# VectorE start-up order: per-tile peaks and scales interleaved with the fp16 weight splits of a pipelined gated graph network kernel

A Trainium2 kernel in raw Bass, reviewed for correctness before it was run.

## The reference

~~~python
import numpy as np
import jax
import jax.numpy as jnp
def _softmax(x, axis=-1):
    return jax.nn.softmax(x, axis=axis)
def _gelu(x):
    return jax.nn.gelu(x, approximate=True)
def _silu(x):
    return jax.nn.silu(x)
def _sigmoid(x):
    return jax.nn.sigmoid(x)
def _layernorm(x, axis=-1, eps=1e-05):
    m = jnp.mean(x, axis=axis, keepdims=True)
    v = jnp.var(x, axis=axis, keepdims=True)
    return (x - m) / jnp.sqrt(v + eps)
def _scatter_add(tgt, idx, src, axis=0):
    return tgt.at[idx].add(src)
def _segment_sum(src, seg, n):
    return jax.ops.segment_sum(src, seg, n)
kernel_name = 'mk_adj_resnorm_d1_adj_r2_4123bd'
def setup_inputs(seed: int=0):
    np.random.seed(seed)
    _w = jnp.asarray
    def _rec_inputs():
        import jax
        import jax.numpy as jnp
        _gk = jax.random.key(seed)
        x = 7.22e-05 + 1 * jax.random.normal(jax.random.fold_in(_gk, 1), (64, 128, 128), jnp.float32)
        _w = (1.0 + jnp.arange(128, dtype=jnp.float32)) ** (-0.5)
        _w = _w / _w.mean()
        _pij = jnp.clip(0.015625 * _w[:, None] * _w[None, :], 0.0, 1.0)
        _a = jax.random.uniform(jax.random.fold_in(_gk, 2), (64, 128, 128)) < _pij
        _af = _a.astype(jnp.float32)
        adj = _af
        _nm = jnp.ones((64, 128), dtype=bool)
        nodemask = jnp.where(_nm, 1.0, 0.0).astype(jnp.float32)
        return (x, adj, nodemask)
    x, adj, nodemask = _rec_inputs()
    def _L0_gnn_setup():
        import jax, jax.numpy as jnp
        import numpy as np
        B, N, D, C, L = (64, 256, 128, 128, 5)
        EDGE_P = 0.02
        def _gru_cell(m, h, w_ih, w_hh, b_ih, b_hh):
            gi = m @ w_ih.T + b_ih
            gh = h @ w_hh.T + b_hh
            i_r, i_z, i_n = jnp.split(gi, 3, axis=-1)
            h_r, h_z, h_n = jnp.split(gh, 3, axis=-1)
            r = jax.nn.sigmoid(i_r + h_r)
            z = jax.nn.sigmoid(i_z + h_z)
            n = jnp.tanh(i_n + r * h_n)
            return (1.0 - z) * n + z * h
        key = jax.random.key(seed)
        ks = jax.random.split(key, 8)
        x = jax.random.normal(ks[0], (B, N, D), dtype=jnp.float32)
        adj = (jax.random.uniform(ks[1], (B, N, N)) < EDGE_P).astype(jnp.float32)
        mask = jnp.ones((B, N), dtype=jnp.float32)
        s = 1.0 / np.sqrt(C).astype(np.float32)
        weight = jax.random.uniform(ks[2], (L, C, C), minval=-s, maxval=s, dtype=jnp.float32)
        w_ih = jax.random.uniform(ks[3], (3 * C, C), minval=-s, maxval=s, dtype=jnp.float32)
        w_hh = jax.random.uniform(ks[4], (3 * C, C), minval=-s, maxval=s, dtype=jnp.float32)
        b_ih = jax.random.uniform(ks[5], (3 * C,), minval=-s, maxval=s, dtype=jnp.float32)
        b_hh = jax.random.uniform(ks[6], (3 * C,), minval=-s, maxval=s, dtype=jnp.float32)
        return dict(x=x, adj=adj, mask=mask, weight=weight, w_ih=w_ih, w_hh=w_hh, b_ih=b_ih, b_hh=b_hh)
    _L0_gnn_all = _L0_gnn_setup()
    _L0_gnn_in = {k: v for k, v in _L0_gnn_all.items() if k in ('weight', 'w_ih', 'w_hh', 'b_ih', 'b_hh')}
    del _L0_gnn_all
    return {'x': x, 'adj': adj, 'nodemask': nodemask, 'L0_gnn_weight': _L0_gnn_in['weight'], 'L0_gnn_w_ih': _L0_gnn_in['w_ih'], 'L0_gnn_w_hh': _L0_gnn_in['w_hh'], 'L0_gnn_b_ih': _L0_gnn_in['b_ih'], 'L0_gnn_b_hh': _L0_gnn_in['b_hh']}
def reference(x, adj, nodemask, L0_gnn_weight, L0_gnn_w_ih, L0_gnn_w_hh, L0_gnn_b_ih, L0_gnn_b_hh):
    import jax
    import jax.numpy as jnp
    def _L0_gnn_ref(x, adj, mask, weight, w_ih, w_hh, b_ih, b_hh):
        import jax, jax.numpy as jnp
        import numpy as np
        B, N, D, C, L = (64, 256, 128, 128, 5)
        EDGE_P = 0.02
        def _gru_cell(m, h, w_ih, w_hh, b_ih, b_hh):
            gi = m @ w_ih.T + b_ih
            gh = h @ w_hh.T + b_hh
            i_r, i_z, i_n = jnp.split(gi, 3, axis=-1)
            h_r, h_z, h_n = jnp.split(gh, 3, axis=-1)
            r = jax.nn.sigmoid(i_r + h_r)
            z = jax.nn.sigmoid(i_z + h_z)
            n = jnp.tanh(i_n + r * h_n)
            return (1.0 - z) * n + z * h
        A = (adj != 0).astype(x.dtype)
        h = x
        for l in range(weight.shape[0]):
            m = jnp.einsum('bnd,de->bne', h, weight[l])
            agg = jnp.einsum('bij,bid->bjd', A, m)
            h = _gru_cell(agg, h, w_ih, w_hh, b_ih, b_hh)
        return h * mask[..., None]
    x = _layernorm(x + _L0_gnn_ref(x, adj, nodemask, L0_gnn_weight, L0_gnn_w_ih, L0_gnn_w_hh, L0_gnn_b_ih, L0_gnn_b_hh), axis=-1)
    return x
_drawn_inputs = setup_inputs
def setup_inputs(seed=0):
    import zlib
    import numpy as np
    out = dict(_drawn_inputs(seed))
    spreads = {}
    factors = {}
    for name, (base, spread) in spreads.items():
        noise = np.random.default_rng([zlib.crc32(name.encode()), seed]).standard_normal(out[name].shape)
        drawn = base * np.exp(spread * noise) if base else spread * noise
        out[name] = jnp.asarray(drawn.astype(out[name].dtype))
    for name, factor in factors.items():
        out[name] = (out[name] * factor).astype(out[name].dtype)
    return out
~~~

## The kernel before

This version deadlocked:

~~~text
DeadlockException: Deadlock detected!
simulate(): machine quiescent with 17 timeline(s) still parked — deadlock:
  core 0 I-1361: parked on SemWait { wait: SyncWait { sync_type: semaphore, id: 146, ant_name: Some("s_scale"), wait_mode: sem_ge_imm, wait_value: Some(10), wait_reg: None }, receive_overhead_ns: 8 }
  core 0 I-1364: parked on DeviceAcquire { device: Engine { engine: Activation, component: WAIT_STAGE }, role: OTHER, parts: DeviceParts { mask: 65535, mode: 0 } }
  core 0 I-1925: parked on SemWait { wait: SyncWait { sync_type: semaphore, id: 123, ant_name: Some("s_whi"), wait_mode: sem_ge_imm, wait_value: Some(4), wait_reg: None }, receive_overhead_ns: 7 }
  core 0 I-1927: parked on DeviceAcquire { device: Engine { engine: DVE, component: WAIT_STAGE }, role: OTHER, parts: DeviceParts { mask: 65535, mode: 0 } }
  core 0 I-2702: parked on SemWait { wait: SyncWait { sync_type: semaphore, id: 134, ant_name: Some("s_hhi"), wait_mode: sem_ge_imm, wait_value: Some(10), wait_reg: None }, receive_overhead_ns: 35 }
  core 0 I-2704: parked on DeviceAcquire { device: Engine { engine: Pool, component: WAIT_STAGE }, role: OTHER, parts: DeviceParts { mask: 65535, mode: 0 } }
  core 0 I-2706: parked on DeviceAcquire { device: Engine { engine: Pool, component: WAIT_STAGE }, role: OTHER, parts: DeviceParts { mask: 65535, mode: 0 } }
  core 0 I-2708: parked on DeviceAcquire { device: Engine { engine: Pool, component: WAIT_STAGE }, role: OTHER, parts: DeviceParts { mask: 65535, mode: 0 } }
[cut]
~~~

~~~python
import concourse.bass as bass
from concourse import mybir
from contextlib import ExitStack
def gated_graph_layers(
    nc: bass.Bass,
    x: bass.AP,
    xT: bass.AP,
    adj: bass.AP,
    maskT: bass.AP,
    weightT: bass.AP,
    w_ihT: bass.AP,
    w_hhT: bass.AP,
    b_ihT: bass.AP,
    b_hhT: bass.AP,
    out: bass.AP,
):
    fp32 = mybir.dt.float32
    fp16 = mybir.dt.float16
    i32 = mybir.dt.int32
    u32 = mybir.dt.uint32
    ALU = mybir.AluOpType
    ACT = mybir.ActivationFunctionType
    AX = mybir.AxisListType
    RMAX = bass.bass_isa.ReduceOp.max
    ds = bass.ds
    GRAPHS, N, C = x.shape
    LAYERS = weightT.shape[0]
    GATES = 3
    PER_TILE = 4
    W = PER_TILE * N
    TILES = 4
    GROUPS = GRAPHS // (PER_TILE * TILES)
    STEPS = LAYERS * TILES
    LAST = LAYERS - 1
    PAD = TILES
    LN_EPS = 1e-5
    GR, GZ, GN = 0, 1, 2
    EXP_ONE = float(1 << 23)
    TOP = 14
    PREP = STEPS - TILES - 5
    NORM = TILES + 4
    STORE = NORM + 2
    RELOAD = 3
    LEAD = 2 * TILES
    def after(base, step):
        return base + (step + 1 + LEAD)
    def after_tile(group, t):
        return group * TILES + (t + 1 + LEAD)
    def layer(step):
        return (step % STEPS) // TILES
    ctx = ExitStack()
    with ctx:
        def sb(name, shape, dt=fp32):
            return ctx.enter_context(nc.sbuf_tensor(name, shape, dt))
        def ps(name):
            return ctx.enter_context(nc.psum_tensor(name, [128, W], fp32))
        def sem(name):
            return ctx.enter_context(nc.semaphore(name))
        wT_sb = sb("wT_sb", [128, LAYERS, C])
        wih_sb = sb("wih_sb", [128, GATES * C])
        whh_sb = sb("whh_sb", [128, GATES * C])
        bih_sb = sb("bih_sb", [128, GATES])
        bhh_sb = sb("bhh_sb", [128, GATES])
        bias_rz = sb("bias_rz", [128, 2])
        whh_hi = sb("whh_hi", [128, GATES * C], fp16)
        whh_lo = sb("whh_lo", [128, GATES * C], fp16)
        u_hi = [sb(f"u_hi{l}", [128, GATES * C], fp16) for l in range(LAYERS)]
        u_lo = [sb(f"u_lo{l}", [128, GATES * C], fp16) for l in range(LAYERS)]
        ident = sb("ident", [128, 128])
        w_peak = sb("w_peak", [128, 3])
        w_peaks = sb("w_peaks", [128, 3])
        w_bound = sb("w_bound", [128, 1])
        w_exp = sb("w_exp", [128, 1], i32)
        omega = sb("omega", [128, 1])
        omega_u = sb("omega_u", [128, 1])
        w_cols = sb("w_cols", [128, 2])
        nodes = sb("nodes", [128, (PAD + GROUPS * TILES) * W])
        mask_sb = sb("mask_sb", [128, PAD * PER_TILE + GRAPHS + PAD * PER_TILE])
        xT_sb = [sb(f"xT_sb{t}", [128, W + 1]) for t in range(TILES)]
        adj_sb = [sb(f"adj_sb{t}", [128, W]) for t in range(TILES)]
        A = [sb(f"A{t}", [128, W], fp16) for t in range(TILES)]
        NEG, SIG, BHN, INV, OUT, MSK = 0, 1, 2, 3, 4, 5
        next_scale = [sb(f"next_scale{t}", [128, MSK + PER_TILE]) for t in range(TILES)]
        scale = [sb(f"scale{t}", [128, MSK + PER_TILE]) for t in range(TILES)]
        peak = [sb(f"peak{t}", [128, 1]) for t in range(TILES)]
        peaks = [sb(f"peaks{t}", [128, 1]) for t in range(TILES)]
        exps = sb("exps", [128, 1], i32)
        hT = [sb(f"hT{t}", [128, W]) for t in range(TILES)]
        h_parts = [sb(f"h_parts{t}", [128, 2 * W], fp16) for t in range(TILES)]
        h_nodes = [sb(f"h_nodes{t}", [128, 2 * W], fp16) for t in range(TILES)]
        total = [sb(f"total{t}", [128, W]) for t in range(TILES)]
        g_hi = [sb(f"g_hi{i}", [128, W], fp16) for i in range(2)]
        g_lo = [sb(f"g_lo{i}", [128, W], fp16) for i in range(2)]
        r_sb = [sb(f"r_sb{i}", [128, W]) for i in range(2)]
        z_sb = [sb(f"z_sb{i}", [128, W]) for i in range(2)]
        n_sb = [sb(f"n_sb{i}", [128, W]) for i in range(2)]
        t_sb = [sb(f"t_sb{i}", [128, W]) for i in range(2)]
        u_sb = [sb(f"u_sb{i}", [128, W]) for i in range(2)]
        d_sb = [sb(f"d_sb{i}", [128, W]) for i in range(2)]
        e_sb = [sb(f"e_sb{i}", [128, W]) for i in range(2)]
        COLS = TILES * PER_TILE
        stats = sb("stats", [128, COLS, 6])
        mean_sum = sb("mean_sum", [128, COLS])
        mean_gap = sb("mean_gap", [128, COLS])
        square_sum = sb("square_sum", [128, COLS])
        var_eps = sb("var_eps", [128, COLS])
        half_bits = sb("half_bits", [128, COLS], u32)
        rstd = sb("rstd", [128, COLS])
        newton = sb("newton", [128, COLS])
        shift = sb("shift", [128, COLS])
        P_hn, P_r, P_in, P_z = ps("P_hn"), ps("P_r"), ps("P_in"), ps("P_z")
        P_agg = [ps("P_agg0"), ps("P_agg1")]
        P_T = ps("P_T")
        P_w = ps("P_w")
        fold_bank = [P_w, P_T, P_hn, P_in, P_z]
        s_weights = sem("s_weights")
        s_load = [sem(f"s_load{t}") for t in range(TILES)]
        s_stored = [sem(f"s_stored{t}") for t in range(TILES)]
        s_node = [sem(f"s_node{t}") for t in range(TILES)]
        s_fill, s_ident, s_zeroed, s_bias, s_consts = sem("s_fill"), sem("s_ident"), sem("s_zeroed"), sem("s_bias"), sem("s_consts")
        s_fold, s_wpeak, s_wpeaks, s_wchain, s_omega = sem("s_fold"), sem("s_wpeak"), sem("s_wpeaks"), sem("s_wchain"), sem("s_omega")
        s_whi, s_wlo = sem("s_whi"), sem("s_wlo")
        s_hn, s_r, s_in, s_z, s_agg = sem("s_hn"), sem("s_r"), sem("s_in"), sem("s_z"), sem("s_agg")
        s_rsig, s_zsig, s_ntanh, s_ghi, s_hhi = sem("s_rsig"), sem("s_zsig"), sem("s_ntanh"), sem("s_ghi"), sem("s_hhi")
        s_t, s_u, s_d, s_h, s_glo = sem("s_t"), sem("s_u"), sem("s_d"), sem("s_h"), sem("s_glo")
        s_e, s_hlo = sem("s_e"), sem("s_hlo")
        s_A, s_peak, s_peaks, s_schain, s_scale, s_start, s_live = (
            sem("s_A"), sem("s_peak"), sem("s_peaks"), sem("s_schain"), sem("s_scale"), sem("s_start"), sem("s_live"))
        s_T, s_unscaled, s_total, s_stats, s_norm = sem("s_T"), sem("s_unscaled"), sem("s_total"), sem("s_stats"), sem("s_norm")
        s_chain, s_rstd = sem("s_chain"), sem("s_rstd")
        def node_cols(tile):
            return ds((tile + PAD) * W, W)
        def gate(ap, g):
            return ap[:, g * C:(g + 1) * C]
        def graph(ap, b):
            return ap[:, b * N:(b + 1) * N]
        def hi(ap):
            return ap[:, 0:W]
        def lo(ap):
            return ap[:, W:2 * W]
        def column(ap, c):
            return ap[:, c:c + 1]
        block = ctx.enter_context(nc.Block())
        @block.sync
        def _(sp):
            def load_tile(group, t):
                g0 = group * (TILES * PER_TILE) + t * PER_TILE
                sp.dma_start(xT_sb[t][:, 0:W].rearrange("c (b n) -> c b n", b=PER_TILE),
                             xT[ds(g0, PER_TILE), :, :].rearrange("b c n -> c b n")).then_inc(s_load[t], 16)
                sp.dma_start(adj_sb[t][:, :].rearrange("i (b j) -> i b j", b=PER_TILE),
                             adj[ds(g0, PER_TILE), :, :].rearrange("b i j -> i b j")).then_inc(s_load[t], 16)
                sp.dma_start(nodes[:, node_cols(group * TILES + t)].rearrange("n (b c) -> n b c", b=PER_TILE),
                             x[ds(g0, PER_TILE), :, :].rearrange("b n c -> n b c")).then_inc(s_load[t], 16)
            def reload_tile(group, t):
                sp.wait_ge(s_d, after(group * STEPS, t))
                load_tile(group + 1, t)
            def store_tile(group, t):
                sp.wait_ge(s_norm, after_tile(group, t))
                g0 = group * (TILES * PER_TILE) + t * PER_TILE
                sp.dma_start(out[ds(g0, PER_TILE), :, :].rearrange("b n c -> n b c"),
                             total[t][:, :].rearrange("n (b c) -> n b c", b=PER_TILE)).then_inc(s_stored[t], 16)
            def to_nodes(base, step):
                t = step % TILES
                sp.wait_ge(s_hlo, after(base, step))
                sp.nop(nofuse=True)
                sp.dma_start_transpose(h_nodes[t][:, :].rearrange("n (b c) -> n b c", b=2 * PER_TILE),
                                       h_parts[t][:, :]).then_inc(s_node[t], 16)
            def group_slots(g, first=False, last=False):
                for k in range(STEPS):
                    to_nodes(g * STEPS, k + TILES - 1)
                    if RELOAD <= k < RELOAD + TILES and not last:
                        reload_tile(g, k - RELOAD)
                    if STORE <= k < STORE + TILES and not first:
                        store_tile(g - 1, k - STORE)
            for t in range(TILES):
                sp.sem_inc(s_stored[t], 32)
            sp.dma_start(wih_sb[:, :], w_ihT).then_inc(s_weights, 16)
            sp.dma_start(wT_sb[:, :, :], weightT.rearrange("l e d -> e l d")).then_inc(s_weights, 16)
            sp.dma_start(whh_sb[:, :], w_hhT).then_inc(s_weights, 16)
            sp.dma_start(bih_sb[:, :], b_ihT).then_inc(s_weights, 16)
            sp.dma_start(bhh_sb[:, :], b_hhT).then_inc(s_weights, 16)
            sp.dma_start(mask_sb[:, PAD * PER_TILE:PAD * PER_TILE + GRAPHS], maskT).then_inc(s_weights, 16)
            for t in range(TILES):
                load_tile(0, t)
            for step in range(TILES - 1):
                to_nodes(0, step)
            group_slots(0, first=True)
            with sp.Fori(1, GROUPS - 1) as g:
                group_slots(g)
            for t in range(TILES):
                sp.wait_ge(s_load[t], 48 * GROUPS)
                sp.sem_inc(s_load[t], 48)
            group_slots(GROUPS - 1, last=True)
            for t in range(TILES):
                store_tile(GROUPS - 1, t)
            for t in range(TILES):
                sp.wait_ge(s_stored[t], 16 * (GROUPS + 2))
        @block.tensor
        def _(pe):
            def three_pass(bank, w_hi, w_lo, m_hi, m_lo, first, last):
                nc.tensor.matmul(bank[:, :], w_hi, m_hi, start=first, stop=False)
                nc.tensor.matmul(bank[:, :], w_hi, m_lo, start=False, stop=False)
                return nc.tensor.matmul(bank[:, :], w_lo, m_hi, start=False, stop=last)
            def aggregate(base, group, step):
                t = step % TILES
                pe.wait_ge(s_node[t], (group * LAYERS + (layer(step) + 1)) * 16)
                if layer(step) == 0:
                    pe.wait_ge(s_A, after_tile(group, t))
                pe.wait_ge(s_glo, after(base, step - 2))
                for b in range(PER_TILE):
                    nc.tensor.matmul(graph(P_agg[step % 2], b), graph(hi(h_nodes[t]), b), graph(A[t], b),
                                     start=True, stop=False)
                    mm = nc.tensor.matmul(graph(P_agg[step % 2], b), graph(lo(h_nodes[t]), b), graph(A[t], b),
                                          start=False, stop=True)
                mm.then_inc(s_agg, 1)
            def transpose(base, group, step):
                t = step % TILES
                pe.wait_ge(s_h, after(base, step))
                pe.wait_ge(s_unscaled, after_tile(group, t - 1))
                for b in range(PER_TILE):
                    mm = nc.tensor.transpose(graph(P_T, b), graph(hT[t], b), ident[:, :])
                mm.then_inc(s_T, 1)
            def slot(base, group, k):
                t, i, l = k % TILES, k % 2, layer(k)
                h = hi(h_parts[t]), lo(h_parts[t])
                g = g_hi[i][:, :], g_lo[i][:, :]
                pe.wait_ge(s_hlo, after(base, k))
                pe.wait_ge(s_rsig, after(base, k - 1))
                three_pass(P_r, gate(whh_hi, GR), gate(whh_lo, GR), *h, True, False)
                pe.wait_ge(s_glo, after(base, k))
                three_pass(P_r, gate(u_hi[l], GR), gate(u_lo[l], GR), *g, False, True).then_inc(s_r, 1)
                pe.wait_ge(s_t, after(base, k - 1))
                three_pass(P_hn, gate(whh_hi, GN), gate(whh_lo, GN), *h, True, True).then_inc(s_hn, 1)
                aggregate(base, group + (k + 1) // STEPS, k + 1)
                pe.wait_ge(s_u, after(base, k - 1))
                three_pass(P_in, gate(u_hi[l], GN), gate(u_lo[l], GN), *g, True, True).then_inc(s_in, 1)
                if layer(k - 2) == LAST:
                    transpose(base, group + (k - 2) // STEPS, k - 2)
                pe.wait_ge(s_zsig, after(base, k - 1))
                three_pass(P_z, gate(whh_hi, GZ), gate(whh_lo, GZ), *h, True, False)
                three_pass(P_z, gate(u_hi[l], GZ), gate(u_lo[l], GZ), *g, False, True).then_inc(s_z, 1)
            for s in (s_hn, s_r, s_in, s_z, s_agg):
                pe.sem_inc(s, LEAD)
            pe.sem_inc(s_T, LEAD - 2)
            pe.wait_ge(s_weights, 96)
            for l in range(LAYERS):
                nc.tensor.matmul(fold_bank[l][:, 0:GATES * C], wT_sb[:, l, :], wih_sb[:, :],
                                 start=True, stop=True).then_inc(s_fold, 1)
            aggregate(0, 0, 0)
            pe.wait_ge(s_wlo, LAYERS + 1)
            pe.wait_ge(s_ident, 1)
            with pe.Fori(0, GROUPS) as g:
                for k in range(STEPS):
                    slot(g * STEPS, g, k)
            end = GROUPS * STEPS
            transpose(end, GROUPS - 1, -2)
            transpose(end, GROUPS - 1, -1)
        @block.scalar
        def _(act):
            def z_gate(base, step):
                act.wait_ge(s_z, after(base, step))
                act.wait_ge(s_e, after(base, step - 2))
                nc.scalar.activation(z_sb[step % 2][:, :], P_z[:, :], ACT.Sigmoid, bias=column(bias_rz, 1),
                                     scale=column(scale[step % TILES], OUT)).then_inc(s_zsig, 1)
            def r_gate(base, group, step):
                if layer(step) == 0:
                    act.wait_ge(s_live, after_tile(group, step % TILES))
                act.wait_ge(s_r, after(base, step))
                act.wait_ge(s_t, after(base, step - 2))
                nc.scalar.activation(r_sb[step % 2][:, :], P_r[:, :], ACT.Sigmoid, bias=column(bias_rz, 0),
                                     scale=column(scale[step % TILES], OUT)).then_inc(s_rsig, 1)
            def n_gate(base, step):
                act.wait_ge(s_u, after(base, step))
                act.wait_ge(s_h, after(base, step - 2))
                nc.scalar.activation(n_sb[step % 2][:, :], u_sb[step % 2][:, :], ACT.Tanh, bias=column(bih_sb, GN),
                                     scale=column(scale[step % TILES], OUT)).then_inc(s_ntanh, 1)
            def aggregate_high(base, step):
                act.wait_ge(s_agg, after(base, step))
                act.wait_ge(s_z, after(base, step - 2))
                nc.scalar.copy(g_hi[step % 2][:, :], P_agg[step % 2][:, :]).then_inc(s_ghi, 1)
            def scaled_start(group, t):
                act.wait_ge(s_load[t], group * 48 + 48)
                act.wait_ge(s_scale, after_tile(group, t))
                nc.scalar.activation(xT_sb[t][:, 0:W], xT_sb[t][:, 0:W], ACT.Copy,
                                     scale=column(next_scale[t], SIG)).then_inc(s_start, 1)
            def state_high(base, group, step):
                t = step % TILES
                act.wait_ge(s_z, after(base, step - TILES))
                if layer(step) == 0:
                    act.wait_ge(s_start, after_tile(group, t))
                    src = xT_sb[t]
                else:
                    act.wait_ge(s_h, after(base, step - TILES))
                    src = hT[t]
                act.wait_ge(s_agg, after(base, step - TILES))
                nc.scalar.copy(hi(h_parts[t]), src[:, 0:W]).then_inc(s_hhi, 1)
            def unscale(group, t):
                act.wait_ge(s_stored[t], group * 16 + 32)
                act.wait_ge(s_T, after_tile(group, t))
                for b in range(PER_TILE):
                    ins = nc.scalar.activation(graph(total[t], b), graph(P_T, b), ACT.Copy,
                                               scale=column(scale[t], MSK + b))
                ins.then_inc(s_unscaled, 1)
            for s in (s_rsig, s_ntanh, s_ghi, s_hhi, s_start):
                act.sem_inc(s, LEAD)
            act.sem_inc(s_zsig, LEAD - 1)
            act.sem_inc(s_unscaled, LEAD - 2)
            act.wait_ge(s_zeroed, 1)
            scaled_start(0, 0)
            state_high(0, 0, 0)
            act.wait_ge(s_omega, 1)
            nc.scalar.activation(whh_hi[:, :], whh_sb[:, :], ACT.Copy, scale=omega[:, :]).then_inc(s_whi, 1)
            for l in range(LAYERS):
                act.wait_ge(s_fold, l + 1)
                nc.scalar.activation(u_hi[l][:, :], fold_bank[l][:, 0:GATES * C], ACT.Copy,
                                     scale=omega_u[:, :]).then_inc(s_whi, 1)
                if 0 < l < TILES - 1:
                    scaled_start(0, l)
                    state_high(0, 0, l)
            for t in range(TILES - 1, TILES):
                scaled_start(0, t)
            act.wait_ge(s_bias, 1)
            aggregate_high(0, 0)
            act.wait_ge(s_wlo, LAYERS + 1)
            with act.Fori(0, GROUPS) as g:
                base = g * STEPS
                for k in range(STEPS):
                    z_gate(base, k - 1)
                    r_gate(base, g, k)
                    aggregate_high(base, k + 1)
                    state_high(base, g + (k + TILES - 1) // STEPS, k + TILES - 1)
                    if PREP + 3 <= k < PREP + 3 + TILES:
                        scaled_start(g + 1, k - PREP - 3)
                    if layer(k - 2) == LAST:
                        unscale(g + (k - 2) // STEPS, (k - 2) % TILES)
                    n_gate(base, k)
            z_gate(GROUPS * STEPS, -1)
            for t in range(TILES - 2, TILES):
                unscale(GROUPS - 1, t)
        @block.vector
        def _(dve):
            def keep_minus(base, step):
                t, i = step % TILES, step % 2
                src = xT_sb[t] if layer(step) == 0 else hT[t]
                dve.wait_ge(s_ntanh, after(base, step))
                dve.wait_ge(s_e, after(base, step - 2))
                nc.vector.scalar_tensor_tensor(out=d_sb[i][:, :], in0=n_sb[i][:, :], scalar=column(scale[t], NEG),
                                               in1=src[:, 0:W], op0=ALU.mult, op1=ALU.add).then_inc(s_d, 1)
            def new_state(base, group, step):
                t, i = step % TILES, step % 2
                dve.wait_ge(s_e, after(base, step))
                dve.wait_ge(s_hlo, after(base, step))
                if layer(step) == 0:
                    dve.wait_ge(s_T, after_tile(group + step // STEPS - 1, t))
                nc.vector.scalar_tensor_tensor(out=hT[t][:, :], in0=n_sb[i][:, :], scalar=column(scale[t], SIG),
                                               in1=e_sb[i][:, :], op0=ALU.mult, op1=ALU.add).then_inc(s_h, 1)
            def reset_hidden(base, group, step):
                i = step % 2
                if layer(step) == 0:
                    dve.wait_ge(s_live, after_tile(group, step % TILES))
                dve.wait_ge(s_hn, after(base, step))
                dve.wait_ge(s_rsig, after(base, step))
                nc.vector.scalar_tensor_tensor(out=t_sb[i][:, :], in0=P_hn[:, :], scalar=column(scale[step % TILES], BHN),
                                               in1=r_sb[i][:, :], op0=ALU.add, op1=ALU.mult).then_inc(s_t, 1)
            def candidate(base, step):
                i = step % 2
                dve.wait_ge(s_in, after(base, step))
                dve.wait_ge(s_t, after(base, step))
                dve.wait_ge(s_ntanh, after(base, step - 2))
                nc.vector.tensor_tensor(u_sb[i][:, :], P_in[:, :], t_sb[i][:, :], ALU.add).then_inc(s_u, 1)
            def aggregate_low(base, step):
                i = step % 2
                dve.wait_ge(s_ghi, after(base, step))
                nc.vector.tensor_tensor(g_lo[i][:, :], P_agg[i][:, :], g_hi[i][:, :], ALU.subtract).then_inc(s_glo, 1)
            def adjacency(base, group, t, step):
                dve.wait_ge(s_load[t], group * 48 + 48)
                dve.wait_ge(s_agg, after(base, step - TILES))
                nc.vector.tensor_scalar(A[t][:, :], adj_sb[t][:, :], 0.0, 1.0 / N, ALU.not_equal, ALU.mult).then_inc(s_A, 1)
            def largest(group, t):
                dve.wait_ge(s_load[t], group * 48 + 48)
                dve.wait_ge(s_peaks, after_tile(group - 1, t))
                nc.vector.tensor_reduce(peak[t][:, :], xT_sb[t][:, :], AX.X, ALU.max,
                                        apply_absolute_value=True).then_inc(s_peak, 1)
            SCALES = 2
            def tile_scales(group, t):
                tile, s = group * TILES + t, next_scale[t]
                def chained(ins, done):
                    ins.then_inc(s_schain, 1)
                    dve.wait_ge(s_schain, tile * SCALES + done)
                dve.wait_ge(s_peaks, after_tile(group, t))
                dve.wait_ge(s_live, after_tile(group - 1, t))
                chained(nc.vector.tensor_scalar(exps[:, :], peaks[t][:, :].bitcast(i32), 1.0 / EXP_ONE, None, ALU.mult), 1)
                nc.vector.tensor_scalar(column(s, SIG).bitcast(i32), exps[:, :], -EXP_ONE, (254 + TOP) * EXP_ONE,
                                        ALU.mult, ALU.add)
                nc.vector.tensor_scalar(column(s, NEG).bitcast(i32), exps[:, :], -EXP_ONE, (254 + TOP - 256) * EXP_ONE,
                                        ALU.mult, ALU.add)
                chained(nc.vector.tensor_scalar(column(s, INV).bitcast(i32), exps[:, :], EXP_ONE, -TOP * EXP_ONE,
                                                ALU.mult, ALU.add), 2)
                nc.vector.tensor_tensor(s[:, BHN:OUT + 1:2], s[:, SIG:INV + 1:2], w_cols[:, :], ALU.mult)
                nc.vector.tensor_scalar(s[:, MSK:MSK + PER_TILE], mask_sb[:, ds((tile + PAD) * PER_TILE, PER_TILE)],
                                        column(s, INV), None, ALU.mult).then_inc(s_scale, 1)
            def row_stats(group, t):
                dve.wait_ge(s_total, after_tile(group, t))
                dve.wait_ge(s_rstd, group + 1)
                for b in range(PER_TILE):
                    ins = nc.vector.bn_stats(stats[:, t * PER_TILE + b, :], graph(total[t], b))
                ins.then_inc(s_stats, 1)
            MOMENTS, GUESS, NEWTON = 6, 2, 4
            CHAIN = MOMENTS + GUESS + 3 * NEWTON
            def chained(ins, count, done):
                ins.then_inc(s_chain, 1)
                dve.wait_ge(s_chain, count * CHAIN + done)
            def moments(count):
                dve.wait_ge(s_stats, after_tile(count, -1))
                even, odd = stats[:, :, 1], stats[:, :, 4]
                chained(nc.vector.tensor_tensor(mean_gap[:, :], even, odd, ALU.subtract), count, 1)
                chained(nc.vector.tensor_tensor(square_sum[:, :], stats[:, :, 2], stats[:, :, 5], ALU.add), count, 2)
                chained(nc.vector.tensor_tensor(mean_gap[:, :], mean_gap[:, :], mean_gap[:, :], ALU.mult), count, 3)
                chained(nc.vector.tensor_scalar(var_eps[:, :], square_sum[:, :], 1.0 / C, LN_EPS, ALU.mult, ALU.add), count, 4)
                chained(nc.vector.tensor_tensor(mean_sum[:, :], even, odd, ALU.add), count, 5)
                chained(nc.vector.scalar_tensor_tensor(out=var_eps[:, :], in0=mean_gap[:, :], scalar=0.25,
                                                       in1=var_eps[:, :], op0=ALU.mult, op1=ALU.add), count, MOMENTS)
            def first_guess(count):
                dve.wait_ge(s_norm, after_tile(count - 2, TILES - 1))
                chained(nc.vector.tensor_scalar(half_bits[:, :], var_eps[:, :].bitcast(u32), 1, None,
                                                ALU.logical_shift_right), count, MOMENTS + 1)
                chained(nc.vector.tensor_scalar(rstd[:, :].bitcast(i32), half_bits[:, :].bitcast(i32), -1.0,
                                                float(0x5F3759DF), ALU.mult, ALU.add), count, MOMENTS + GUESS)
            def newton_step(count, i):
                done = MOMENTS + GUESS + i * NEWTON
                chained(nc.vector.tensor_tensor(newton[:, :], rstd[:, :], rstd[:, :], ALU.mult), count, done + 1)
                chained(nc.vector.tensor_tensor(newton[:, :], newton[:, :], var_eps[:, :], ALU.mult), count, done + 2)
                chained(nc.vector.tensor_scalar(newton[:, :], newton[:, :], -0.5, 1.5, ALU.mult, ALU.add), count, done + 3)
                chained(nc.vector.tensor_tensor(rstd[:, :], rstd[:, :], newton[:, :], ALU.mult), count, done + 4)
            def mean_shift(count):
                nc.vector.scalar_tensor_tensor(out=shift[:, :], in0=mean_sum[:, :], scalar=-0.5, in1=rstd[:, :],
                                               op0=ALU.mult, op1=ALU.mult).then_inc(s_rstd, 1)
            for s in (s_t, s_u, s_glo, s_A, s_peak, s_scale):
                dve.sem_inc(s, LEAD)
            for s in (s_d, s_h):
                dve.sem_inc(s, LEAD - 1)
            dve.sem_inc(s_stats, LEAD - 4)
            for t in range(TILES):
                ins = nc.vector.memset(xT_sb[t][:, W:W + 1], 1.0)
            ins.then_inc(s_fill, 1)
            dve.wait_ge(s_fill, 1)
            dve.wait_ge(s_weights, 96)
            nc.vector.tensor_reduce(w_peak[:, 0:1], wT_sb[:, :, :], AX.XY, ALU.max, apply_absolute_value=True)
            nc.vector.tensor_reduce(w_peak[:, 1:2], wih_sb[:, :], AX.X, ALU.max, apply_absolute_value=True)
            nc.vector.tensor_reduce(w_peak[:, 2:3], whh_sb[:, :], AX.X, ALU.max,
                                    apply_absolute_value=True).then_inc(s_wpeak, 1)
            largest(0, 0)
            def w_chained(ins, done):
                ins.then_inc(s_wchain, 1)
                dve.wait_ge(s_wchain, done)
            dve.wait_ge(s_wpeaks, 1)
            w_chained(nc.vector.scalar_tensor_tensor(out=w_bound[:, :], in0=w_peaks[:, 0:1], scalar=float(N * C),
                                                     in1=w_peaks[:, 1:2], op0=ALU.mult, op1=ALU.mult), 1)
            w_chained(nc.vector.tensor_tensor(w_bound[:, :], w_bound[:, :], w_peaks[:, 2:3], ALU.max), 2)
            w_chained(nc.vector.tensor_scalar(w_bound[:, :], w_bound[:, :], 2.0 ** -60, None, ALU.max), 3)
            w_chained(nc.vector.tensor_scalar(w_exp[:, :], w_bound[:, :].bitcast(i32), 1.0 / EXP_ONE, None, ALU.mult), 4)
            nc.vector.tensor_scalar(omega[:, :].bitcast(i32), w_exp[:, :], -EXP_ONE, (254 + TOP) * EXP_ONE, ALU.mult, ALU.add)
            w_chained(nc.vector.tensor_scalar(w_cols[:, 1:2].bitcast(i32), w_exp[:, :], EXP_ONE, -TOP * EXP_ONE,
                                              ALU.mult, ALU.add), 5)
            nc.vector.tensor_scalar(omega_u[:, :], omega[:, :], float(N), None, ALU.mult)
            nc.vector.tensor_tensor(w_cols[:, 0:1], column(bhh_sb, GN), omega[:, :], ALU.mult).then_inc(s_omega, 1)
            adjacency(0, 0, 0, 0)
            nc.vector.tensor_tensor(bias_rz[:, :], bih_sb[:, 0:2], bhh_sb[:, 0:2], ALU.add).then_inc(s_bias, 1)
            largest(0, 1)
            tile_scales(0, 0)
            dve.wait_ge(s_whi, 1)
            nc.vector.scalar_tensor_tensor(out=whh_lo[:, :], in0=whh_sb[:, :], scalar=omega[:, :], in1=whh_hi[:, :],
                                           op0=ALU.mult, op1=ALU.subtract).then_inc(s_wlo, 1)
            for l in range(LAYERS):
                dve.wait_ge(s_whi, l + 2)
                nc.vector.scalar_tensor_tensor(out=u_lo[l][:, :], in0=fold_bank[l][:, 0:GATES * C], scalar=omega_u[:, :],
                                               in1=u_hi[l][:, :], op0=ALU.mult, op1=ALU.subtract).then_inc(s_wlo, 1)
                if 1 < l + 1 < TILES:
                    largest(0, l + 1)
            for t in range(1, TILES):
                tile_scales(0, t)
            aggregate_low(0, 0)
            adjacency(0, 0, 1, 1)
            with dve.Fori(0, GROUPS) as g:
                base = g * STEPS
                for k in range(STEPS):
                    keep_minus(base, k - 1)
                    if PREP <= k < PREP + TILES:
                        largest(g + 1, k - PREP)
                    if k == NORM - 4:
                        moments(g)
                    if k == NORM - 3:
                        first_guess(g)
                    reset_hidden(base, g, k)
                    aggregate_low(base, k + 1)
                    if NORM - 3 <= k < NORM:
                        newton_step(g, k - (NORM - 3))
                    new_state(base, g, k - 1)
                    if PREP + 2 <= k < PREP + 2 + TILES:
                        tile_scales(g + 1, k - PREP - 2)
                    candidate(base, k)
                    if k == NORM - 1:
                        mean_shift(g)
                    if layer(k + 2) == 0:
                        adjacency(base, g + (k + 2) // STEPS, (k + 2) % TILES, k + 2)
                    if layer(k - 4) == LAST:
                        row_stats(g + (k - 4) // STEPS, (k - 4) % TILES)
            end = GROUPS * STEPS
            keep_minus(end, -1)
            new_state(end, GROUPS, -1)
            for t in range(TILES):
                row_stats(GROUPS - 1, t)
            moments(GROUPS)
            first_guess(GROUPS)
            for i in range(3):
                newton_step(GROUPS, i)
            mean_shift(GROUPS)
        @block.gpsimd
        def _(pool):
            def keep_part(base, step):
                i = step % 2
                pool.wait_ge(s_zsig, after(base, step))
                pool.wait_ge(s_d, after(base, step))
                nc.gpsimd.tensor_tensor(e_sb[i][:, :], z_sb[i][:, :], d_sb[i][:, :], ALU.mult).then_inc(s_e, 1)
            def state_low(base, step):
                t = step % TILES
                src = xT_sb[t] if layer(step) == 0 else hT[t]
                pool.wait_ge(s_hhi, after(base, step))
                nc.gpsimd.tensor_tensor(lo(h_parts[t]), src[:, 0:W], hi(h_parts[t]), ALU.subtract).then_inc(s_hlo, 1)
            def peak_of_all(t):
                nc.gpsimd.partition_all_reduce(peaks[t][:, :], peak[t][:, :], 128, RMAX).then_inc(s_peaks, 1)
            def wait_for_live(base, group, t, step):
                pool.wait_ge(s_scale, after_tile(group, t))
                pool.wait_ge(s_start, after_tile(group, t))
                pool.wait_ge(s_h, after(base, step - TILES))
                pool.wait_ge(s_unscaled, after_tile(group - 1, t))
            def make_live(t):
                nc.gpsimd.tensor_copy(scale[t][:, :], next_scale[t][:, :]).then_inc(s_live, 1)
            def residual(group, t):
                nc.gpsimd.tensor_tensor(total[t][:, :], total[t][:, :], nodes[:, node_cols(group * TILES + t)],
                                        ALU.add).then_inc(s_total, 1)
            def normalize(t):
                for b in range(PER_TILE):
                    col = t * PER_TILE + b
                    ins = nc.gpsimd.tensor_scalar(graph(total[t], b), graph(total[t], b), column(rstd, col),
                                                  column(shift, col), ALU.mult, ALU.add)
                ins.then_inc(s_norm, 1)
            pool.sem_inc(s_e, LEAD - 1)
            pool.sem_inc(s_total, LEAD - 3)
            pool.sem_inc(s_norm, LEAD - TILES)
            for s in (s_hlo, s_peaks, s_live):
                pool.sem_inc(s, LEAD)
            for t in range(TILES):
                nc.gpsimd.memset(total[t][:, :], 0.0)
                nc.gpsimd.memset(scale[t][:, :], 0.0)
                nc.gpsimd.memset(hT[t][:, :], 0.0)
            nc.gpsimd.memset(n_sb[1][:, :], 0.0)
            nc.gpsimd.memset(nodes[:, 0:PAD * W], 0.0)
            nc.gpsimd.memset(stats[:, :, :], 0.0)
            nc.gpsimd.memset(mask_sb[:, PAD * PER_TILE + GRAPHS:], 0.0)
            nc.gpsimd.memset(ident[:, :], 0.0).then_inc(s_zeroed, 1)
            pool.wait_ge(s_zeroed, 1)
            pool.wait_ge(s_wpeak, 1)
            nc.gpsimd.partition_all_reduce(w_peaks[:, :], w_peak[:, :], 128, RMAX).then_inc(s_wpeaks, 1)
            nc.gpsimd.affine_select(out=ident[:, :], in_=ident[:, :], compare_op=ALU.not_equal, fill=1.0,
                                    base=0, pattern=[[-1, 128]], channel_multiplier=1).then_inc(s_ident, 1)
            for t in range(TILES):
                pool.wait_ge(s_peak, after_tile(0, t))
                peak_of_all(t)
                if t == 0:
                    wait_for_live(0, 0, 0, 0)
                    make_live(0)
                if t < TILES - 1:
                    state_low(0, t)
            with pool.Fori(0, GROUPS) as g:
                base = g * STEPS
                for k in range(STEPS):
                    if PREP + 1 <= k < PREP + 1 + TILES:
                        pool.wait_ge(s_peak, after_tile(g + 1, k - PREP - 1))
                    if layer(k - 3) == LAST:
                        pool.wait_ge(s_unscaled, after_tile(g + (k - 3) // STEPS, (k - 3) % TILES))
                    if k == NORM:
                        pool.wait_ge(s_rstd, g + 1)
                    if layer(k + 1) == 0:
                        wait_for_live(base, g + (k + 1) // STEPS, (k + 1) % TILES, k + 1)
                    keep_part(base, k - 1)
                    if layer(k - 3) == LAST:
                        residual(g + (k - 3) // STEPS, (k - 3) % TILES)
                    state_low(base, k + TILES - 1)
                    if PREP + 1 <= k < PREP + 1 + TILES:
                        peak_of_all(k - PREP - 1)
                    if layer(k + 1) == 0:
                        make_live((k + 1) % TILES)
                    if NORM <= k < NORM + TILES:
                        normalize(k - NORM)
            end = GROUPS * STEPS
            pool.wait_ge(s_unscaled, after_tile(GROUPS - 1, 1))
            keep_part(end, -1)
            residual(GROUPS - 1, 1)
            for t in range(2, TILES):
                pool.wait_ge(s_unscaled, after_tile(GROUPS - 1, t))
                residual(GROUPS - 1, t)
            pool.wait_ge(s_rstd, GROUPS + 1)
            for t in range(TILES):
                normalize(t)
def kernel(x, adj, nodemask, L0_gnn_weight, L0_gnn_w_ih, L0_gnn_w_hh, L0_gnn_b_ih, L0_gnn_b_hh):
    import numpy as np
    import concourse.bacc as bacc
    from concourse import mybir as mb
    from concourse.bass_utils import run_bass_kernel_spmd
    x = np.asarray(x)
    c = x.shape[2]
    laid_out = {
        "x": x,
        "xT": x.transpose(0, 2, 1),
        "adj": np.asarray(adj),
        "maskT": np.asarray(nodemask).T,
        "weightT": np.asarray(L0_gnn_weight).transpose(0, 2, 1),
        "w_ihT": np.asarray(L0_gnn_w_ih).T,
        "w_hhT": np.asarray(L0_gnn_w_hh).T,
        "b_ihT": np.asarray(L0_gnn_b_ih).reshape(3, c).T,
        "b_hhT": np.asarray(L0_gnn_b_hh).reshape(3, c).T,
    }
    nc = bacc.Bacc("TRN2", target_bir_lowering=False, num_devices=1)
    arrays, args = {}, []
    for name, a in laid_out.items():
        a = np.ascontiguousarray(a)
        arrays[f"in_{name}"] = a
        args.append(nc.dram_tensor(f"in_{name}", a.shape, mb.dt.from_np(a.dtype), kind="ExternalInput").ap())
    args.append(nc.dram_tensor("out_h", x.shape, mb.dt.from_np(x.dtype), kind="ExternalOutput").ap())
    gated_graph_layers(nc, *args)
    r = run_bass_kernel_spmd(nc, [arrays], core_ids=[0])
    return r.results[0]["out_h"]
~~~

## The change

The kernel runs five gated graph layers plus a residual layer norm over 64 graphs. Work is software-pipelined by hand over four tiles of four graphs, and fp16 high/low pairs stand in for fp32 matmuls. The edit reorders VectorE's prologue so that, for tiles 1 to 3, the absolute peak is taken before the weight split of the same index and the power-of-two scales follow that split. ScalarE can then scale and split tiles 1 and 2 between its folded-weight conversions, and tile 0's scales are ready sooner.

~~~diff
--- before.py
+++ after.py
@@ -463,23 +463,22 @@
             w_chained(nc.vector.tensor_scalar(w_cols[:, 1:2].bitcast(i32), w_exp[:, :], EXP_ONE, -TOP * EXP_ONE,
                                               ALU.mult, ALU.add), 5)
             nc.vector.tensor_scalar(omega_u[:, :], omega[:, :], float(N), None, ALU.mult)
             nc.vector.tensor_tensor(w_cols[:, 0:1], column(bhh_sb, GN), omega[:, :], ALU.mult).then_inc(s_omega, 1)
+            tile_scales(0, 0)
             adjacency(0, 0, 0, 0)
             nc.vector.tensor_tensor(bias_rz[:, :], bih_sb[:, 0:2], bhh_sb[:, 0:2], ALU.add).then_inc(s_bias, 1)
-            largest(0, 1)
-            tile_scales(0, 0)
             dve.wait_ge(s_whi, 1)
             nc.vector.scalar_tensor_tensor(out=whh_lo[:, :], in0=whh_sb[:, :], scalar=omega[:, :], in1=whh_hi[:, :],
                                            op0=ALU.mult, op1=ALU.subtract).then_inc(s_wlo, 1)
             for l in range(LAYERS):
+                if 0 < l < TILES:
+                    largest(0, l)
                 dve.wait_ge(s_whi, l + 2)
                 nc.vector.scalar_tensor_tensor(out=u_lo[l][:, :], in0=fold_bank[l][:, 0:GATES * C], scalar=omega_u[:, :],
                                                in1=u_hi[l][:, :], op0=ALU.mult, op1=ALU.subtract).then_inc(s_wlo, 1)
-                if 1 < l + 1 < TILES:
-                    largest(0, l + 1)
-            for t in range(1, TILES):
-                tile_scales(0, t)
+                if 0 < l < TILES:
+                    tile_scales(0, l)
             aggregate_low(0, 0)
             adjacency(0, 0, 1, 1)
             with dve.Fori(0, GROUPS) as g:
                 base = g * STEPS
~~~

## The check

The check is the build for the chip, then a run in the instruction-level simulator with its race detector on. The run must end, and the outputs must be finite and agree with the reference within bounds. The ways it can end:

A. it passes
B. a data race: two accesses to the same memory (SBUF, PSUM or DRAM) that nothing orders, a PSUM bank conflict among them
C. a semaphore race: a wait that different increments can meet, or an increment or clear that is not ordered with a wait and can change what the wait sees
D. deadlock or hang: instructions wait on each other for ever, whether the build finds the cycle, the simulator stops, or the run times out
E. NaN or inf turns up in an output or on the way
F. wrong values: finite, but they differ from the reference by more than the check allows
G. a read of memory that was never written or still holds another tile's data, or an access out of bounds
H. the build refuses the kernel: no space, an operand or instruction that the hardware rules do not allow, or a check of the builder such as low-precision accumulation
I. the chip stops the program with an error

## The review, before the run

**Start-up cycle (area of the edit).** ScalarE runs `u_hi[l]`, then for l = 1, 2 `scaled_start(0, l)`, which waits `s_scale` >= 9+l.
- Before the edit, VectorE produced `s_scale` 10 only after all five `u_lo`, and those needed `s_whi` up to 6.
- Tile 0: `tile_scales(0, 0)` gives `s_scale` 9. ScalarE then reaches `whh_hi`, so `s_whi` is 1.
- l=1: `largest(0,1)` gives `s_peak` 10, and `s_whi` 3 needs only `s_fold` 2. `tile_scales(0,1)` needs `s_peaks` 10, which GpSimd gives after `make_live(0)` and `state_low(0,0)`. Both depend only on tile 0.
- l=2: `s_whi` 4 follows `scaled_start(0,1)`, now released. `s_peaks` 11 follows `state_low(0,1)`, which needs `s_hhi` 10, already reachable.
- l=3: `s_whi` 5 and `s_peaks` 12 follow the same way. l=4 takes `s_wlo` to 6, which PE and ScalarE await.
- `s_schain` is used in tile order 0 to 3, two increments each, matching `tile * SCALES + done`.

**New adjacency of `w_cols`.** `tile_scales(0,0)` now directly follows the write of `w_cols[:, 0:1]`. Its reader comes after two waits on later VectorE completions, so in-order completion covers it. SIG and NEG before INV rely on the same rule. The Trainium skill's "VectorE: DVE Perf Modes" says such a read needs a semaphore, and a later instruction's semaphore supplies one.

**Steady state, first trips.**
- k=0: PE needs `s_hlo` 9, `s_glo` 9, `s_A` 10 and `s_zsig` 8. ScalarE's phantom `z_gate(base, -1)` lifts `s_zsig` from 7 to 8.
- k=0 to 2: phantom transposes take `s_T` 6→8, `unscale` takes `s_unscaled` 6→8, and residuals take `s_total` 5→8. Every wait is met.
- Tail: `s_total` 5+16+3 = 24, `s_norm` 4+16+4 = 24, `s_stored` 32+64 = 96. The phantom group 4 load wait of 240 is met by `sp.sem_inc(s_load[t], 48)`.

**Reuse in flight, safe.**
- `h_parts` and `h_nodes`: `s_z` and `s_agg` of step-4.
- `hT`: `s_e` and `s_hlo`, plus `s_T` in layer 0.
- `g_hi`/`g_lo`: `s_z` of step-2. `e_sb`: `s_d`, issued after the previous `new_state`.
- `scale`: all four waits of `wait_for_live`. `xT_sb` reload: `s_d`.
- PSUM: `P_r`, `P_hn`, `P_in`, `P_z` and `P_agg` are rewritten only after `s_rsig`, `s_t`, `s_u`, `s_zsig` and `s_glo`. Fold banks are reused only after `s_wlo` 6.

**Semaphores.** Each starting offset is added by the engine that later increments the semaphore, or by SP for DMA counts. Shared DMA counts are awaited at their full total (96, or multiples of 48).

**Least trusted place.** `z_gate(0, -1)` reads `P_z[:, :]`, 512 columns. Only the fold has written that bank, through `fold_bank[l][:, 0:GATES * C]`, which is 384 columns.
- PE's first real write to `P_z` waits for this very read, so columns 384–511 are NaN in the simulator. A zero scale does not clear them.
- NaN then runs through `z_sb[1]`, `e_sb[1]`, graph 3 of `hT[3]`, `P_T`, `total[3]` and column 15 of `stats` and `rstd`.
- It stays in the phantom group. Step 3 reads `xT_sb[3]` and then overwrites `hT[3]`. `unscale(0,3)` rewrites `total[3]`, `row_stats` rewrites `stats`, and the first group's slots skip the store through `not first`.
- The outputs are therefore finite. Only a per-instruction NaN or never-written check would stop the run.

**Numerics and space.** Scaled states stay at or below 2^15, inside fp16. NEG is −SIG by wraparound, and `1/N` is exact in fp16. The fold is `W·w_ihᵀ` as the reference needs. Three Newton steps suffice. SBUF use is about 145 KB per partition, and the eight banks are all used.

Chances: A 0.60, B 0.05, C 0.03, D 0.04, E 0.16, F 0.03, G 0.07, H 0.01, I 0.01.

Forecast: A.

## The result

The version read memory that it had not written, or went out of bounds.

~~~text
RuntimeError: Attempt to read data for psum tensor P_z (id: 4) accessed memory that's partially uninitialized
~~~

## The repair

A later version passed the same check. Against the failing version:

~~~diff
--- before.py
+++ after.py
@@ -247,7 +247,7 @@
                 nc.tensor.matmul(fold_bank[l][:, 0:GATES * C], wT_sb[:, l, :], wih_sb[:, :],
                                  start=True, stop=True).then_inc(s_fold, 1)
             aggregate(0, 0, 0)
-            pe.wait_ge(s_wlo, LAYERS + 1)
+            pe.wait_ge(s_wlo, LAYERS + 2)
             pe.wait_ge(s_ident, 1)
             with pe.Fori(0, GROUPS) as g:
                 for k in range(STEPS):
@@ -321,7 +321,7 @@
                 scaled_start(0, t)
             act.wait_ge(s_bias, 1)
             aggregate_high(0, 0)
-            act.wait_ge(s_wlo, LAYERS + 1)
+            act.wait_ge(s_wlo, LAYERS + 2)
             with act.Fori(0, GROUPS) as g:
                 base = g * STEPS
                 for k in range(STEPS):
@@ -478,6 +478,7 @@
                                                in1=u_hi[l][:, :], op0=ALU.mult, op1=ALU.subtract).then_inc(s_wlo, 1)
                 if 0 < l < TILES:
                     tile_scales(0, l)
+            nc.vector.memset(P_z[:, GATES * C:W], 0.0).then_inc(s_wlo, 1)
             aggregate_low(0, 0)
             adjacency(0, 0, 1, 1)
             with dve.Fori(0, GROUPS) as g:
~~~

## Which parts matter

Each of these was run through the same check:

- only the part of the repair at lines 250 to 250 (from `pe.wait_ge(s_wlo, LAYERS + 1)`) of the failing version: read memory that it had not written, or went out of bounds, as before
- only the part of the repair at lines 324 to 324 (from `act.wait_ge(s_wlo, LAYERS + 1)`) of the failing version: deadlocked ("DeadlockException: Deadlock detected! / simulate(): machine quiescent with 18 timeline(s) still parked — deadlock: /   core 0 I-1388: parked on SemWait { wait: SyncWait { sync_type: semaphore, id: 124, ant_name: Some("s_wlo"), wait_mode: sem_ge_imm, wait_value: Some(7), wait_reg: None }, receive_overhead_ns: 4 }")
- only the part of the repair at lines 481 to 481 (from `aggregate_low(0, 0)`) of the failing version: failed with a data race ("PsumBankConflict: PSUM bank conflict (core 0): Activation READ(P_z) and the earlier DVE WRITE(P_z) both use PSUM bank 3, partitions 0-31, and nothing orders them: the earlier instruction is DVE instruction #52 and engine Activation is only synchronized with DVE instructions through #51. Two engines may not access one 2048-byte PSUM bank within the same 32-partition quadrant at the same time, reads included and whether or not their bytes overlap (here partitions 0-127 on DVE and 0-127 on Activation): the bank is one single-ported RAM per partition and the")
- the repair without its part at lines 250 to 250 (from `pe.wait_ge(s_wlo, LAYERS + 1)`) of the failing version: passed the check
- the repair without its part at lines 324 to 324 (from `act.wait_ge(s_wlo, LAYERS + 1)`) of the failing version: failed with a data race ("PsumBankConflict: PSUM bank conflict (core 0): Activation READ(P_z) and the earlier DVE WRITE(P_z) both use PSUM bank 3, partitions 0-31, and nothing orders them: the earlier instruction is DVE instruction #52 and engine Activation is only synchronized with DVE instructions through #51. Two engines may not access one 2048-byte PSUM bank within the same 32-partition quadrant at the same time, reads included and whether or not their bytes overlap (here partitions 0-127 on DVE and 0-127 on Activation): the bank is one single-ported RAM per partition and the")
- the repair without its part at lines 481 to 481 (from `aggregate_low(0, 0)`) of the failing version: deadlocked ("DeadlockException: Deadlock detected! / simulate(): machine quiescent with 5 timeline(s) still parked — deadlock: /   core 0 I-1388: parked on SemWait { wait: SyncWait { sync_type: semaphore, id: 124, ant_name: Some("s_wlo"), wait_mode: sem_ge_imm, wait_value: Some(7), wait_reg: None }, receive_overhead_ns: 4 }")

## Why

**The fault.** ScalarE's main loop begins each trip with `z_gate(base, k - 1)`. On the first trip, with g = 0 and k = 0, this is `z_gate(0, -1)`, a phantom step that fills the pipeline. It runs `nc.scalar.activation(z_sb[step % 2][:, :], P_z[:, :], ACT.Sigmoid, ...)` over all W = 4 × 128 = 512 columns of the bank.

By then only one instruction has written `P_z`. `fold_bank = [P_w, P_T, P_hn, P_in, P_z]`, so the fold for l = 4 writes `fold_bank[l][:, 0:GATES * C]`, which is columns 0 to 383. Columns 384 to 511 have never been written, which fits the message's "partially uninitialized".

**Why no real write comes first.** The phantom read waits for `s_z` >= `after(0, -1)` = 8, and PE has already added LEAD = 8. It waits for `s_e` >= `after(0, -3)` = 6, and GpSimd has added 7. Both pass with no work done.

PE's first full write of `P_z`, at k = 0, stands behind `pe.wait_ge(s_zsig, after(base, k - 1))`, a wait for 8. ScalarE preloads `s_zsig` with `LEAD - 1` = 7, so the eighth increment is the phantom read itself. The read always comes first.

**Relation to the edit.** The reordering in VectorE's prologue did not create this. In the deadlocked version ScalarE was parked on `s_scale` >= 10, which lies before its loop in code order, so the read was never reached. Once the start-up cycle was gone, the older fault showed.

**What the repair does.** `nc.vector.memset(P_z[:, GATES * C:W], 0.0).then_inc(s_wlo, 1)` writes the missing 128 columns and makes the total of `s_wlo` 7: one for `whh_lo`, five for `u_lo`, one for the memset. Raising ScalarE's wait to `LAYERS + 2` = 7 orders the phantom read behind it. The runs of parts show that both are needed:

- With only the memset (line 481), ScalarE still waits for 6. Its read of `P_z` is unordered with VectorE's write, and the tool reports a PSUM bank conflict.
- With only ScalarE's wait (line 324), only six increments exist. ScalarE stops at `act.wait_ge(s_wlo, LAYERS + 2)` before its loop and never gets past it.
- Without the memset, the other two parts leave PE and ScalarE both waiting before their loops for a seventh increment that no line makes. That is the deadlock reported.

**The part that is not needed.** Line 250, PE's wait, can be left out: that repair passed. PE's first loop write to `P_z` already waits for `s_zsig` 8, which follows the phantom read, which follows the memset through line 324. With line 250 alone, PE can never enter its loop, yet the uninitialised read still occurs. That confirms that the read depends on nothing PE does in its loop.

**Cure or silence.** The repair gives the phantom step a defined operand, so the read itself is cured. By reading the code, the phantom result never reaches the output. It passes through `z_sb[1]`, `e_sb[1]`, `hT[3]` and `total[3]`, all rewritten later, and the first group's slots skip the store through `not first`. No run shows what the stored values would have been without the check.

**Not settled.** The message names neither the instruction nor the columns. The identification rests on the code and on the conflict report, which sets an Activation read of `P_z` after VectorE's memset. ScalarE's one earlier read of that bank, for `u_hi[4]`, covers only written columns and comes before the memset; its later reads follow PE's full writes.

## On a chip

Probably only the checker objects. The Trainium skill's "PSUM — Partial Sum Buffer" says that PSUM keeps whatever the previous kernel left, so the 128 columns would hold stale data (or zeros, for the first kernel in a fresh process); by the code, a finite value is multiplied by the zeroed `scale[3]`, and even a NaN stays in the phantom group, which is never stored. This rests on that page and on reading the code, and was not run on a chip.

## The review in hindsight

The review found the exact place, with the right columns and the right reason: "Only the fold has written that bank", and PE's first real write waits for this very read. It then chose another letter. The step that went wrong is the weight given to "Only a per-instruction NaN or never-written check would stop the run."

That sentence names the check that did stop the run, and the chances then treat it as unlikely with no ground given. The trace of where the NaN goes answers whether the output is harmed. It does not answer whether the read is allowed, and a read of never-written memory is a failure of its own in the list of outcomes. Having shown that 128 of 512 columns were unwritten at the read, the review should have put G first, where it gave 0.07.

The code gave a further sign. The prologue zeroes other operands of the phantom steps, such as `total`, `scale`, `hT` and `n_sb[1]`; nothing does so for the last quarter of `P_z`.

The review's account of the start-up order agrees with the runs: the failing version got past the old deadlock, and the repaired version kept that order and passed.

## What to carry to other kernels

In a software pipeline whose semaphores are preloaded so that phantom steps run, list every operand that those steps read, PSUM banks included, and find the write that covers its full extent and the wait that orders the read behind it. A bank borrowed earlier for a narrower result is only partly written. Here a read of partly unwritten PSUM stopped the simulator although, by the code, the value never reaches an output. When a deadlock is removed, check the code behind it afresh, and when an initialising write with its increment is added behind the last increment that the reader's wait counts, raise the reader's wait with it: here either one alone failed.
